# A change to a kernel

A Trainium2 kernel in raw Bass. Each change is traced through the code before it is run; then its result is given, and at the end why.

## The inputs

From the reference program:

~~~python
kernel_name = 'mk_vit_tower_d1_tok_img1024_r4_e47d9e'
~~~

The reference program's inputs, by name, type and shape:

~~~text
x: float32 [64, 3, 96, 96]
L0_tok_cls_token: float32 [1, 1, 256]
L0_tok_cls_pos_embedding: float32 [1, 1, 256]
L0_tok_ln1_g: float32 [768]
L0_tok_ln1_b: float32 [768]
L0_tok_W: float32 [768, 256]
L0_tok_bias: float32 [256]
L0_tok_ln2_g: float32 [256]
L0_tok_ln2_b: float32 [256]
L0_attn_Wqkv: float32 [256, 768]
L0_attn_bqkv: float32 [768]
L0_attn_Wout: float32 [256, 256]
L0_attn_bout: float32 [256]
L0_ffn_W1: float32 [1024, 256]
L0_ffn_b1: float32 [1024]
L0_ffn_W2: float32 [256, 1024]
L0_ffn_b2: float32 [256]
~~~

## The kernel

This version passes the check below. Parts that the changes do not touch are left out, as marked.

~~~python
from contextlib import ExitStack
import numpy as np
import concourse.bass as bass
from concourse import mybir
ALU = mybir.AluOpType
ACT = mybir.ActivationFunctionType
AX = mybir.AxisListType
F32 = mybir.dt.float32
BF16 = mybir.dt.bfloat16
B, CH, IMG, PS = 64, 3, 96, 16
HP = IMG // PS
TOK = HP * HP + 1
D = 256
NH, HD = 16, 16
F = 1024
PD = CH * PS * PS
KP = PD // 128
NT = B * TOK // 128
RL = B * TOK - 128 * NT
COLS = B * TOK
NP = B // 2
PW = 2 * TOK
K3 = 3 * TOK
# ... lines 24 to 30 stand in the diff
NW = F * D
def head_order():
    return [4 * r + 2 * c + e for c in range(2) for r in range(4) for e in range(2)]
def shape_constants():
    token = np.minimum(128 * np.arange(NT + 1)[None, :] + np.arange(128)[:, None], B * TOK - 1)
    pos = (token % TOK).astype(np.float32)
    inv = (1.0 / np.float32(10000.0) ** (np.arange(0, HD, 2, dtype=np.float32) / np.float32(HD))).astype(np.float32)
    ang = pos[:, :, None] * np.concatenate([inv, inv])
    cos, sin = np.cos(ang), np.sin(ang)
    sin[:, :, :HD // 2] *= -1
# ... lines 41 to 55 left out
FTAB = 128 + NH + 2 + 2 + 2 + TOK + D
NTAB = FTAB + 2 * (NT + 1) * HD
def live(t, n):
    return not isinstance(t, int) or 0 <= t < n
def steps(eng, body, first, last, end, begin=0):
    for s in range(begin, first):
        body(s, s % 2)
    with eng.Fori(first, last - 1, 2) as s:
        body(s, 0)
        body(s + 1, 1)
    for s in range(last, end):
        body(s, s % 2)
def vit_block(nc, a, out):
    with ExitStack() as ctx:
        def sb(name, shape, dt=F32):
            return ctx.enter_context(nc.sbuf_tensor(name, shape, dt))
        def sem(name):
            return ctx.enter_context(nc.semaphore(name))
        tab = sb("tab", [128, NTAB])
        ident = tab[:, 0:128]
        vmask_o, pmask_o = 128, 128 + NH
# ... lines 77 to 80 left out
        byp = sb("byp", [128, 2 * KP + 2])
        b1n, g1, b_v = byp[:, 0:KP], byp[:, KP:2 * KP], byp[:, 2 * KP:2 * KP + 2]
        wide = sb("wide", [128, 2 * D + F])
        g2, fb1, fb2 = wide[:, 0:D], wide[:, D:D + F], wide[:, D + F:2 * D + F]
        w_qk = sb("w_qk", [128, 2, 2 * D])
        w_v = sb("w_v", [128, 2, D])
        w_o = sb("w_o", [128, 2, D])
        w1t = sb("w1t", [128, 2, F], BF16)
        w2t = sb("w2t", [128, 8, D], BF16)
        pos_rows = sb("pos_rows", [K3, 5 * D], BF16)
        PE_ROWS, C_ROWS, QK_ROWS, O_ROWS = (0, D), (D, 2 * D), (2 * D, 4 * D), (4 * D, 5 * D)
        hot = sb("hot", [K3, COLS], BF16)
        onesf = sb("onesf", [128, 128])
        ones_c = sb("ones_c", [128, 1])
        nhalf = sb("nhalf", [128, 1])
        less_magic = sb("less_magic", [128, 1])
        identb = sb("identb", [128, 128], BF16)
        wabs = sb("wabs", [128, 2])
        wsc = sb("wsc", [128, 2])
# ... lines 100 to 107 stand in the diff
                n = int(np.prod(shape)) // (2 if dt == BF16 else 1)
                part = region[:, at:at + n]
                at += n
                if dt == BF16:
                    part = part.bitcast(BF16)
                if len(shape) > 1:
                    names = "abc"[:len(shape)]
                    sizes = {k: int(z) for k, z in zip(names, shape)}
                    part = part.rearrange(f"p ({' '.join(names)}) -> p {' '.join(names)}", **sizes)
                made.append(part)
            assert at <= region.shape[1], (at, region.shape)
            return made
        early = qkT[:, :, :].rearrange("p m c -> p (m c)")
        w_raw, offs, brow, bhi, bres, bmid = carve(early, [
            ([KP, D], F32), ([7 * D], F32), ([2 * D], F32), ([5 * D], BF16), ([5 * D], F32), ([5 * D], BF16)])
        cls0, cls1, b2n, bfix, qko = (offs[0:K3, a * D:b * D] for a, b in ((0, 1), (1, 2), (2, 3), (3, 4), (4, 7)))
        pix = ximg[:, :, :].rearrange("p t n -> p (t n)")
        GPX = 6 * PD
        w1, w2 = carve(pix[:, 0:GPX], [([2, F], F32), ([8, D], F32)])
        hd0, hd1, fq0, fq1, n2T0, n2T1 = carve(pix[:, 0:GPX], [
# ... lines 128 to 137 stand in the diff
            "cset crow bmix b_hi b_res b_mid b_done wg_done hot_done "
# ... lines 139 to 146 stand in the diff
        ).split()
        S = {n: sem(n) for n in names}
        ld_x = [sem(f"ld_x{t}") for t in range(NT + 1)]
        def cols(canvas, t, n):
            return canvas[:, :, bass.ds(128 * t, n)]
        def spread_row(v, n, parts=128):
            return bass.AP(v.tensor, v.offset, [[0, parts], [1, n]])
        def two(name, shape, dt=F32):
            return [sb(f"{name}{u}", shape, dt) for u in range(2)]
        xn = two("xn", [128, PD])
        xT = two("xT", [128, KP, 128])
        st = two("st", [128, 4, 6])
        mv = two("mv", [128, 4, 2])
# ... lines 160 to 165 stand in the diff
        qr = two("qr", [128, 2 * D])
        def rows(t):
            return RL if isinstance(t, int) and t == NT else 128
        def war(eng, s, t, behind=2):
            if not isinstance(t, int) or t >= behind:
                eng.wait_ge(S[s], t - behind + 1)
        def apart(eng, s, n):
            eng.wait_ge(s, n)
            eng.sem_inc(S["apart"], 1)
        ps_xT = bass.AP(ps, 0, [[4096, 128], [128, KP], [1, 128]])
        def ps_y(u):
# ... lines 177 to 199 stand in the diff
        def _(sp):
            def load_x(t):
                n = rows(t)
                sp.dma_start(ximg[0:n, t, :], a["x"][128 * t:128 * t + n, :]).then_inc(ld_x[t], 16)
            w_rows = a["W"].rearrange("(k p) n -> p k n", p=128)
            load_x(0)
            sp.dma_start(w_raw[:, 0:3, :], w_rows[:, 0:3, :]).then_inc(S["ld_w"], 16)
            sp.dma_start(offs[0:48, :], spread_row(a["offsets"], 7 * D, 48)).then_inc(S["ld_offs"], 16)
# ... lines 208 to 220 stand in the diff
                n = rows(t)
                sp.dma_start(flat_out[128 * t:128 * t + n, :], ob[t % 2][0:n, :]).then_inc(S[f"stored{t % 2}"], 16)
            sp.wait_ge(S["stored0"], 16 * (NT // 2 + 1))
            sp.wait_ge(S["stored1"], 16 * (NT // 2))
        @block.tensor
        def _(pe):
            pe.wait_ge(S["ld_w"], 32)
            pe.wait_ge(S["ld_byp"], 16)
            for k in range(KP):
                mm = pe.matmul(ps[0:K3, 6, 0:D], bass.AP(byp, k, [[2 * KP + 2, 128], [0, K3]]), w_raw[:, k, :],
# ... lines 231 to 236 stand in the diff
            def turn_pixels(t):
                pe.wait_ge(S["x_norm"], t + 1)
                war(pe, "x_evac", t, 1)
                n = rows(t)
                for k in range(KP):
                    mm = pe.transpose(ps_xT[:, k, 0:n], xn[t % 2][0:n, 128 * k:128 * k + 128], ident[0:n, 0:n])
                mm.then_inc(S["x_turned"], 1)
            def patch_product(t):
                pe.wait_ge(S["x_evac"], t + 1)
                war(pe, "y_mid", t)
                if t == 0:
                    pe.wait_ge(S["wg_done"], 1)
                n, dst = rows(t), ps_y(t % 2)
                for k in range(KP):
                    pe.matmul(dst[0:n, :], xT[t % 2][:, k, 0:n], w_in[:, k, :], start=(k == 0), stop=False)
                if t == 0:
                    pe.wait_ge(S["hot_done"], 1)
                    pe.wait_ge(S["b_done"], 1)
                add_rows(dst[0:n, :], t, C_ROWS).then_inc(S["y_ready"], 1)
# ... lines 256 to 264 stand in the diff
                mm.then_inc(S["h_turned"], 1)
            def qk_product(t):
                pe.wait_ge(S["h_canvas"], t + 1)
                war(pe, "qk_rot", t, 1)
                if t == 0:
                    pe.wait_ge(S["ld_qk"], 16)
# ... lines 271 to 277 stand in the diff
                war(pe, "qk_canvas", t, 1)
                n = rows(t)
                for k in range(4):
                    mm = pe.transpose(ps_qkT[:, k, 0:n], qr[t % 2][0:n, 128 * k:128 * k + 128], ident[0:n, 0:n])
                mm.then_inc(S["qk_turned"], 1)
            def patch_step(s):
# ... lines 284 to 287 left out
                if live(s - 1, NT + 1):
                    patch_product(s - 1)
                if live(s, NT + 1):
# ... lines 291 to 298 stand in the diff
            pe.wait_ge(S["x_evac"], NT + 1)
# ... lines 300 to 387 stand in the diff
                pe.wait_ge(S["g_stage"], t + 1)
                war(pe, "r_sum", t, 1)
                n = rows(t)
                for k in range(2):
                    pe.matmul(ps_z[0:n, :], aS[u][:, k, 0:n], w_o[:, k, :], start=(k == 0), stop=False)
                add_rows(ps_z[0:n, :], t, O_ROWS).then_inc(S["z_ready"], 1)
            def turn_n(t, u):
                pe.wait_ge(S["r_q"], t + 1)
                war(pe, "n_evac", t, 1)
                n = rows(t)
                for k in range(2):
                    mm = pe.transpose(ps_nT[:, k, 0:n], nq[u][0:n, 128 * k:128 * k + 128], identb[0:n, 0:n])
                mm.then_inc(S["n_turned"], 1)
            def up(t, u):
# ... lines 402 to 404 left out
                for j in range(2):
                    for k in range(2):
                        mm = pe.matmul(ps_f(u)[0:n, 512 * j:512 * j + 512], nT[u][:, k, 0:n],
                                       w1t[:, k, 512 * j:512 * j + 512], start=(k == 0), stop=(k == 1))
                mm.then_inc(S["f_ready"], 1)
            def turn_hidden(t, u):
# ... lines 411 to 413 left out
                for k in range(8):
                    mm = pe.transpose(ps_n2T[:, k, 0:n], fq[u][0:n, 128 * k:128 * k + 128], identb[0:n, 0:n])
                mm.then_inc(S["f_turned"], 1)
            def down(t, u):
# ... lines 418 to 420 left out
                for k in range(8):
                    mm = pe.matmul(ps_e[0:n, :], n2T[u][:, k, 0:n], w2t[:, k, :], start=(k == 0), stop=(k == 7))
                mm.then_inc(S["e_ready"], 1)
            def ffn_step(s, u):
# ... lines 425 to 429 left out
                    out_product(s, u)
                if live(s - 2, NT + 1):
                    turn_n(s - 2, u)
# ... lines 433 to 440 stand in the diff
            v.memset(onesf[:, :], 1.0)
            v.memset(ones_c[:, :], 1.0)
            v.memset(less_magic[:, :], -MAGIC)
            v.memset(nhalf[:, :], -0.5).then_inc(S["cset"], 1)
            def htile(t):
                return h[:, :, :].rearrange("p t d -> p (t d)")[:, bass.ds(D * t, D)]
# ... lines 447 to 476 left out
            def y_centre(t):
                n = rows(t)
                v.scalar_tensor_tensor(out=ymid[t % 2][0:n, :], in0=ps_y(t % 2)[0:n, :], scalar=mv[t % 2][0:n, 1, 0:1],
                                       in1=g2[0:n, :], op0=ALU.subtract, op1=ALU.mult).then_inc(S["y_mid"], 1)
            def h_first(t):
# ... lines 482 to 485 left out
                v.scalar_tensor_tensor(out=h[0:n, t, :], in0=ymid[t % 2][0:n, :], scalar=rs[t % 2][0:n, 1:2],
                                       in1=ps_pos[0:n, :], op0=ALU.mult, op1=ALU.add).then_inc(S["h_ready"], 1)
# ... lines 488 to 511 left out
            v.wait_ge(S["ld_offs"], 32)
            v.tensor_tensor(cls0, cls0, cls1, ALU.add).then_inc(S["bmix"], 1)
            v.scalar_tensor_tensor(out=b2n, in0=b2n, scalar=tcol(patch_o), in1=tab[0:K3, pe_o:pe_o + D],
                                   op0=ALU.mult, op1=ALU.add).then_inc(S["bmix"], 1)
            v.wait_ge(S["crow"], 1)
            v.tensor_tensor(bfix, ps[0:K3, 6, 0:D], bfix, ALU.add).then_inc(S["bmix"], 1)
            v.wait_ge(S["bmix"], 2)
            v.scalar_tensor_tensor(out=brow[0:K3, 0:D], in0=cls0, scalar=tcol(cls_o), in1=b2n,
                                   op0=ALU.mult, op1=ALU.add).then_inc(S["bmix"], 1)
            v.wait_ge(S["bmix"], 3)
            v.tensor_scalar(brow[0:K3, D:2 * D], bfix, tcol(patch_o), None, ALU.mult).then_inc(S["bmix"], 1)
            v.wait_ge(S["b_hi"], 1)
# ... lines 524 to 529 stand in the diff
            def rotate_cos(t):
                u = t % 2
                v.wait_ge(S["qk_ready"], t + 1)
                war(v, "qk_sum", t)
                n = rows(t)
                cosb = bass.AP(tab, cos_o + HD * t, [[NTAB, n], [0, nh], [1, HD]])
                v.tensor_tensor(qa[u][0:n, :].rearrange("p (h d) -> p h d", d=HD),
                                ps_qk[0:n, :].rearrange("p (h d) -> p h d", d=HD), cosb, ALU.mult)
            def rotate_sin(t):
# ... lines 539 to 542 left out
                v.tensor_tensor(qb[u][0:n, :].rearrange("p (h a i) -> p h a i", a=2, i=HD // 2), turned, sinb,
                                ALU.mult).then_inc(S["qk_rot"], 1)
# ... lines 545 to 573 left out
            leave_out(pos_rows[:, qo], bmid[0:K3, qo], 1, bres[0:K3, qo]).then_inc(S["b_done"], 1)
# ... lines 575 to 577 left out
            v.tensor_scalar(wsc[:, :], ps_w, 1.0 / NW, EPS, ALU.mult, ALU.max).then_inc(S["w_sc"], 1)
            v.wait_ge(S["w_sc"], 1)
            v.reciprocal(wrc[:, :], wsc[:, :]).then_inc(S["w_rc"], 1)
            def ternary(i, wf, wt):
                v.wait_ge(S["w_rc"], 1)
                v.tensor_scalar(wf[:, :, :], wf[:, :, :], wrc[:, i:i + 1], MAGIC, ALU.mult, ALU.add
# ... lines 584 to 586 left out
                v.tensor_scalar(wf[:, :, :], wf[:, :, :], -MAGIC, -1.0, ALU.add, ALU.max).then_inc(S["w_q"], 1)
                yield
                v.wait_ge(S["w_q"], 2 * i + 2)
                v.tensor_scalar(wt[:, :, :], wf[:, :, :], 1.0, None, ALU.min).then_inc(S["w_done"], 1)
                yield
            for _ in ternary(0, w1, w1t):
# ... lines 593 to 645 stand in the diff
                v.tensor_tensor(htile(t)[0:n], ps_z[0:n, :], htile(t)[0:n], ALU.add).then_inc(S["r_sum"], 1)
                yield
                apart(v, S["r_sum"], t + 1)
# ... lines 649 to 654 left out
                v.tensor_scalar(rs[u][0:n, 3:4], mv[u][0:n, 3, 1:2], EPS, None, ALU.add).then_inc(S["r_var"], 1)
                yield
            def normalise_tokens(t, u):
                v.wait_ge(S["r_rstd"], t + 1)
                n = rows(t)
                v.tensor_scalar(hn[u][0:n, :], htile(t)[0:n], mv[u][0:n, 3, 0:1], rs[u][0:n, 3:4],
                                ALU.subtract, ALU.mult).then_inc(S["r_norm"], 1)
            def quantise(x, i, src, dst, t, u, before, free=None):
# ... lines 663 to 674 left out
                v.reciprocal(sc[u][0:n, c + 2:c + 3], sc[u][0:n, c + 1:c + 2]).then_inc(S[f"{x}_rc"], 1)
# ... lines 676 to 686 left out
                v.tensor_scalar(dst[0:n, :], src[0:n, :], -MAGIC, None, ALU.add).then_inc(S[f"{x}_q"], 1)
                yield
            def finish(t, u):
# ... lines 690 to 695 left out
                v.scalar_tensor_tensor(out=ob[u][0:n, :], in0=ps_e[0:n, :], scalar=sc[u][0:n, 7:8],
                                       in1=htile(t)[0:n], op0=ALU.mult, op1=ALU.add).then_inc(S["e_out"], 1)
# ... lines 698 to 711 left out
        def _(act):
            act.dma_start(byp[:], a["by_partition"]).then_inc(S["ld_byp"], 16)
            act.dma_start(tab[:, 0:FTAB], a["table"][:, 0:FTAB]).then_inc(S["ld_tab"], 16)
            act.dma_start(w_raw[:, 3:6, :], a["W"].rearrange("(k p) n -> p k n", p=128)[:, 3:6, :]).then_inc(S["ld_w"], 16)
            act.dma_start(offs[48:112, :], spread_row(a["offsets"], 7 * D, 64)).then_inc(S["ld_offs"], 16)
            act.dma_start(wide[:, :], spread_row(a["rows"], 2 * D + F)).then_inc(S["ld_wide"], 16)
            act.dma_start(tab[:, FTAB:NTAB], a["table"][:, FTAB:NTAB]).then_inc(S["ld_rot"], 16)
            act.preload_act_table(ACT.Exp)
            def pixels_normal(t):
# ... lines 721 to 724 left out
                act.activation(xn[t % 2][0:n, :], ximg[0:n, t, :], ACT.Identity, bias=nmr[t % 2][0:n, 0:1],
                               scale=rs[t % 2][0:n, 0:1]).then_inc(S["x_norm"], 1)
            def pixels_out(t):
                act.wait_ge(S["x_turned"], t + 1)
                war(act, "y_ready", t)
                n = rows(t)
                act.activation(xT[t % 2][:, :, 0:n], ps_xT[:, :, 0:n], ACT.Copy).then_inc(S["x_evac"], 1)
            def h_normal(t):
                act.wait_ge(S["h_nmr"], t + 1)
                war(act, "h_turned", t)
                n = rows(t)
                act.activation(hn[t % 2][0:n, :], h[0:n, t, :], ACT.Identity, bias=nmr[t % 2][0:n, 1:2],
# ... lines 737 to 754 stand in the diff
                    qk_out(s - 6)
                if live(s, NT + 1):
                    pixels_out(s)
# ... lines 758 to 760 left out
            for k in range(KP):
                ins = act.activation(w_in[:, k, :], w_raw[:, k, :], ACT.Copy, scale=g1[:, k:k + 1])
            ins.then_inc(S["wg_done"], 1)
            pixels_out(0)
            qo, py = slice(2 * D, 5 * D), slice(0, 2 * D)
            act.wait_ge(S["bmix"], 5)
# ... lines 767 to 773 stand in the diff
            for s in range(1, NT - 2):
                patch_step(s)
            act.wait_ge(S["ld_f1"], 16)
            act.activation(w1t[:, :, :], w1[:, :, :], ACT.Abs, accum_out=wabs[:, 0:1]).then_inc(S["w_abs"], 1)
            patch_step(NT - 2)
            act.wait_ge(S["ld_f2"], 16)
# ... lines 780 to 819 stand in the diff
                war(act, "f_ready", t)
                n = rows(t)
                act.activation(nT[u][:, :, 0:n], ps_nT[:, :, 0:n], ACT.Copy).then_inc(S["n_evac"], 1)
            def hidden_scaled(t, u):
                act.wait_ge(S["f_ready"], t + 1)
                act.wait_ge(S["r_dsc"], t + 1)
                war(act, "f_q", t)
                n = rows(t)
                act.activation(hd[u][0:n, :], ps_f(u)[0:n, :], ACT.Copy, scale=sc[u][0:n, 3:4]
# ... lines 829 to 839 left out
            def hidden_out(t, u):
# ... lines 841 to 843 left out
                act.activation(n2T[u][:, :, 0:n], ps_n2T[:, :, 0:n], ACT.Copy).then_inc(S["f_evac"], 1)
# ... lines 845 to 853 left out
                if live(s - 2, NT + 1):
                    n_out(s - 2, u)
            steps(act, ffn_step, F_FIRST, F_LAST, NT + 6)
# ... lines 857 to 862 stand in the diff
                pool.tensor_tensor(rs[u][0:n, i:i + 1], rs[u][0:n, i:i + 1], nhalf[0:n, :], ALU.pow
                                   ).then_inc(S[done], 1)
            def add_rotated(t):
                u = t % 2
                pool.wait_ge(S["qk_rot"], t + 1)
                war(pool, "qk_turned", t)
                n = rows(t)
                pool.tensor_tensor(qr[u][0:n, :], qa[u][0:n, :], qb[u][0:n, :], ALU.add).then_inc(S["qk_sum"], 1)
            def shift(i, c, t, ready, done):
                pool.wait_ge(S[ready], t + 1)
                n = rows(t)
                pool.tensor_scalar(nmr[t % 2][0:n, i:i + 1], mv[t % 2][0:n, c, 0:1], rs[t % 2][0:n, c:c + 1], -1.0,
                                   ALU.mult, ALU.mult).then_inc(S[done], 1)
# ... lines 876 to 888 left out
            pool.wait_ge(S["ld_tab"], 16)
            pool.tensor_scalar(hot[:, :].rearrange("p (b t) -> p b t", t=TOK),
                               bass.AP(tab, hot_o, [[NTAB, K3], [0, B], [1, TOK]]), 1.0, None, ALU.mult
# ... lines 892 to 919 stand in the diff
                n = rows(t)
                if isinstance(t, int) and t < F_FIRST:
                    pool.wait_ge(S["o_canvas"], min(NP, (128 * t + 127) // PW + 1) if t < 2 else NP)
                pool.tensor_tensor(aS[u][:, :, 0:n], qkT[:, 0:2, bass.ds(128 * t, n)],
                                   bass.AP(ones_c, 0, [[1, 128], [0, 2], [0, n]]), ALU.mult
                                   ).then_inc(S["g_stage"], 1)
            def add_down_offset(t, u):
# ... lines 927 to 929 left out
                pool.tensor_tensor(ht, ht, fb2[0:n, :], ALU.add).then_inc(S["r_bias"], 1)
            def add_up_offset(t, u):
                pool.wait_ge(S["f_scaled"], t + 1)
                n = rows(t)
                pool.tensor_tensor(hd[u][0:n, :], hd[u][0:n, :], fb1[0:n, :], ALU.add).then_inc(S["f_bias"], 1)
# ... lines 935 to 983 left out
~~~

## The check

Each version is built for the chip and then run in the instruction-level simulator with its race detector on. The run must end, and the outputs must be finite and agree with the reference within bounds. A version can fail by a data race, a semaphore race, a deadlock, NaN or inf, wrong values, a read of memory that it has not written, or a refusal by the build. The simulator fills memory that was never written with NaN and refuses most reads of bytes that still belong to an earlier tile. The race detector takes semaphore waits and drains, with what follows from them, as order. Queue order serves between TensorE's matmuls and transposes, except in the row-tile case below; on another engine it does not order a compute instruction's write after an earlier compute instruction's read, whatever the distance. It also counts as data races, when nothing orders them, two engines on one PSUM bank and 32-partition quadrant, reads included; two matmuls from different row tiles of one tiling mode into one bank and quadrant; and two Pool instructions in which different Q7 cores both read or both write the same 16 partitions, the cores being counted from each operand's start partition. A wait on an engine's compute instruction covers its earlier compute instructions. Most reads of SBUF or PSUM bytes last written under another tensor's name are refused, padding included.

## Change 1, to the kernel above

~~~diff
--- before.py
+++ after.py
@@ -24,7 +24,8 @@
 SPAN = 64 + TOK
 V3 = 3 * TOK
 VW = HD + 1
-HG = 6
+HC = NH // 2
+VROW = 2 * HC * VW
 EPS = 1e-5
 MAGIC = 12582912.0
 QB = 127.0
@@ -100,8 +101,8 @@
         wrc = sb("wrc", [128, 2])
         ximg = sb("ximg", [128, NT + 1, PD])
         h = sb("h", [128, NT + 1, D])
-        hnT = sb("hnT", [128, 2, COLS])
-        qkT = sb("qkT", [128, 4, COLS])
+        qkT = sb("qkT", [128, 6, COLS])
+        vsc = nc.dram_tensor("vsc", (COLS + 16, VROW), F32, kind="Internal").ap()
         def carve(region, layout):
             at, made = 0, []
             for shape, dt in layout:
@@ -128,10 +129,11 @@
             ([F], F32), ([F], F32), ([F], BF16), ([F], BF16), ([8, 128], BF16), ([8, 128], BF16)])
         hd, fq, n2T = (hd0, hd1), (fq0, fq1), (n2T0, n2T1)
         later = carve(pix[:, GPX:NT * PD], 2 * [
-            ([2, PW], F32), ([2, 2, PW], F32), ([NH], F32), ([NH * TOK], F32), ([HG, 128], F32), ([2, 2, V3], F32),
-            ([2, NH * VW], F32), ([NH], F32), ([D], F32),
-            ([2, 128], F32), ([D], BF16), ([2, 128], BF16), ([8], F32), ([D], F32)])
-        qst, kst, mx, pr, pT, vds, vbd, rec, at, aS, nq, nT, sc, ob = zip(later[:14], later[14:])
+            ([NH, 64], F32), ([HC, 2, TOK], F32), ([NH], F32), ([NH], F32),
+            ([2, 128], F32), ([D], BF16), ([2, 128], BF16), ([8], F32), ([D], F32)]
+            + 4 * [([2, 2, HC * VW], F32)] + 4 * [([D], F32)])
+        pr, pT, mx, rec, aS, nq, nT, sc, ob = zip(later[:9], later[9:18])
+        vb, at = later[18:22], later[22:26]
         ps = ctx.enter_context(nc.psum_tensor("ps", [128, 8, 512], F32))
         names = (
             "apart ld_tab ld_rot ld_w ld_byp ld_offs ld_wide ld_qk ld_v ld_o ld_f1 ld_f2 "
@@ -139,8 +141,9 @@
             "x_stat x_aggr x_var x_rstd x_nmr x_norm x_turned x_evac y_ready pos_ready y_stat y_aggr y_var y_rstd y_mid h_ready "
             "h_stat h_aggr h_var h_rstd h_nmr h_norm h_turned h_canvas qk_ready qk_rot qk_sum qk_turned qk_canvas "
             "w_abs w_tot w_sc w_rc w_q w_done "
-            "a_init a_stage s_ready s_max s_sub s_exp p_turned bank5 p5_evac p_evac v_evac v_turned v_block "
-            "o_ready o_rec o_norm o_canvas "
+            "orow v_ready v_evac v_ones v_stored0 v_stored1 v_zero vb0 vb1 vb2 vb3 "
+            "a_init s_ready s_max s_sub s_exp p_turned4 p_turned5 p_evac4 p_evac5 "
+            "o_ready o_rec o_norm o_turned4 o_turned5 o_canvas4 o_canvas "
             "g_stage z_ready r_sum r_stat r_aggr r_var r_rstd r_norm r_amax r_xs r_rc r_dsc r_rnd r_q r_bias n_turned "
             "n_evac f_ready f_scaled f_bias f_gelu f_amax f_xs f_rc f_dsc f_rnd f_q f_turned f_evac e_ready e_out "
             "stored0 stored1"
@@ -160,6 +163,8 @@
         rs = two("rs", [128, 4])
         nmr = two("nmr", [128, 2])
         ymid = two("ymid", [128, D])
+        hnT = two("hnT", [128, 2, 128])
+        vt = two("vt", [128, 2, HC, VW])
         hn = two("hn", [128, D])
         qa = two("qa", [128, 2 * D])
         qb = two("qb", [128, 2 * D])
@@ -177,23 +182,26 @@
             return ps[:, (2, 7)[u], 0:D]
         ps_pos = ps[:, 3, 0:D]
         ps_hT = ps[:, 4, 0:D].rearrange("p (k c) -> p k c", k=2)
+        ps_v = ps[:, 4, D:2 * D]
         ps_qk = ps[:, 5, :]
         ps_qkT = ps[:, 6, :].rearrange("p (k c) -> p k c", k=4)
-        ps_s = bass.AP(ps, 0, [[4096, 128], [512, 4], [TOK, 4], [1, TOK]])
-        ps_pT = ps[:, 4, 0:5 * SPAN].rearrange("p (g c) -> p g c", c=SPAN)
-        ps_p5 = ps[:, 5, 0:SPAN]
-        ps_aT = ps[:, 5, 128:128 + 2 * SPAN].rearrange("p (m c) -> p m c", m=2)
-        ps_v = ps[:, 5, 352:352 + 2 * PW].rearrange("p (m c) -> p m c", m=2)
-        ps_vT = ps[:, 6, :]
+        ps_s = bass.AP(ps, 0, [[4096, SPAN], [512, 4], [TOK, 4], [1, TOK]])
         ps_w = ps[:, 0, 0:2]
-        ps_o = ps[:, 7, 0:NH * VW].rearrange("p (h c) -> p h c", c=VW)
+        O_AT = 4 * SPAN
+        def ps_pT(b):
+            return bass.AP(ps, 512 * b, [[4096, SPAN], [SPAN, 4], [64, 2], [1, TOK]])
+        def ps_aT(b):
+            return bass.AP(ps, 512 * b + O_AT, [[4096, 128], [64, 2], [1, TOK]])
+        def ps_o(u):
+            return ps[0:SPAN, 6 + u, 0:NH * VW].rearrange("p (h c) -> p h c", c=VW)
+        def tiles_of(p):
+            return (PW * p + PW - 1) // 128 + 1
         ps_z = ps[:, 0, 0:D]
         ps_nT = ps[:, 1, 0:128].bitcast(BF16).rearrange("p (k c) -> p k c", k=2)
         def ps_f(u):
             return bass.AP(ps, 1024 + 1024 * u, [[4096, 128], [1, F]])
         ps_n2T = ps[:, 6, :].bitcast(BF16).rearrange("p (k c) -> p k c", k=8)
         ps_e = ps[:, 7, 0:D]
-        A_FIRST, A_LAST = 6, NP
         F_FIRST, F_LAST = 8, NT
         block = ctx.enter_context(nc.Block())
         @block.sync
@@ -208,13 +216,35 @@
             load_x(1)
             sp.dma_start(w_qk[:], a["Wqk"].rearrange("(k p) n -> p k n", p=128)).then_inc(S["ld_qk"], 16)
             load_x(2)
-            for t in range(3, NT + 1):
+            sp.dma_start(w_o[:], a["Wo"].rearrange("(k p) n -> p k n", p=128)).then_inc(S["ld_o"], 16)
+            load_x(3)
+            sp.dma_start(w_v[:], a["Wv"].rearrange("(k p) n -> p k n", p=128)).then_inc(S["ld_v"], 16)
+            for t in range(4, NT + 1):
                 load_x(t)
-            sp.dma_start(w_v[:], a["Wv"].rearrange("(k p) n -> p k n", p=128)).then_inc(S["ld_v"], 16)
-            sp.dma_start(w_o[:], a["Wo"].rearrange("(k p) n -> p k n", p=128)).then_inc(S["ld_o"], 16)
-            sp.wait_ge(S["x_norm"], 6)
-            sp.dma_start(w1[:], a["W1"].rearrange("(k p) n -> p k n", p=128)).then_inc(S["ld_f1"], 16)
-            sp.dma_start(w2[:], a["W2"].rearrange("(k p) n -> p k n", p=128)).then_inc(S["ld_f2"], 16)
+            def store_values(t):
+                n = 128 if t < NT else RL + 16
+                sp.wait_ge(S["v_evac"], t + 1)
+                sp.dma_start(vsc[128 * t:128 * t + n, :], vt[t % 2][0:n, :, :, :].rearrange("p e g c -> p (e g c)")
+                             ).then_inc(S[f"v_stored{t % 2}"], 16)
+            def load_values(p):
+                if p < 4:
+                    sp.wait_ge(S["v_zero"], 1)
+                else:
+                    sp.wait_ge(S["o_ready"], p - 3)
+                for e in range(2):
+                    src = bass.AP(vsc.tensor, PW * p * VROW + e * HC * VW,
+                                  [[VROW, 48], [TOK * VROW, 2], [1, HC * VW]])
+                    sp.dma_start(vb[p % 4][64 * e:64 * e + 48, :, e, :], src).then_inc(S[f"vb{p % 4}"], 16)
+            for t in range(NT + 1):
+                store_values(t)
+                if t == 3:
+                    sp.wait_ge(S["x_norm"], 6)
+                    sp.dma_start(w1[:], a["W1"].rearrange("(k p) n -> p k n", p=128)).then_inc(S["ld_f1"], 16)
+                    sp.dma_start(w2[:], a["W2"].rearrange("(k p) n -> p k n", p=128)).then_inc(S["ld_f2"], 16)
+            sp.wait_ge(S["v_stored0"], 16 * (NT // 2 + 1))
+            sp.wait_ge(S["v_stored1"], 16 * (NT // 2))
+            for p in range(NP):
+                load_values(p)
             flat_out = out.rearrange("b t d -> (b t) d")
             for t in range(NT + 1):
                 sp.wait_ge(S["e_out"], t + 1)
@@ -231,6 +261,12 @@
                                start=(k == 0), stop=(k == KP - 1))
             mm.then_inc(S["crow"], 1)
             pe.wait_ge(S["ld_tab"], 16)
+            def out_offset():
+                pe.wait_ge(S["ld_o"], 16)
+                for k in range(2):
+                    mm = pe.matmul(ps[0:K3, 5, 0:D], bass.AP(byp, 2 * KP + k, [[2 * KP + 2, 128], [0, K3]]),
+                                   w_o[:, k, :], start=(k == 0), stop=(k == 1))
+                mm.then_inc(S["orow"], 1)
             def add_rows(dst, t, which, only=False):
                 a0, a1 = which
                 return pe.matmul(dst, hot[:, bass.ds(128 * t, rows(t))], pos_rows[:, a0:a1], start=only, stop=True)
@@ -256,9 +292,19 @@
             def position_rows(t):
                 war(pe, "h_ready", t, 1)
                 add_rows(ps_pos[0:rows(t), :], t, PE_ROWS, only=True).then_inc(S["pos_ready"], 1)
+            def value_product(t):
+                pe.wait_ge(S["h_canvas"], t + 1)
+                war(pe, "v_evac", t, 1)
+                if t == 0:
+                    pe.wait_ge(S["ld_v"], 16)
+                n = rows(t)
+                for k in range(2):
+                    mm = pe.matmul(ps_v[0:n, :], hnT[t % 2][:, k, 0:n], w_v[:, k, :], start=(k == 0), stop=(k == 1))
+                mm.then_inc(S["v_ready"], 1)
             def turn_h(t):
                 pe.wait_ge(S["h_norm"], t + 1)
                 war(pe, "h_canvas", t, 1)
+                war(pe, "v_evac", t, 2)
                 n = rows(t)
                 for k in range(2):
                     mm = pe.transpose(ps_hT[:, k, 0:n], hn[t % 2][0:n, 128 * k:128 * k + 128], ident[0:n, 0:n])
@@ -271,7 +317,7 @@
                     pe.wait_ge(S["b_done"], 2)
                 n = rows(t)
                 for k in range(2):
-                    pe.matmul(ps_qk[0:n, :], hnT[:, k, 128 * t:128 * t + n], w_qk[:, k, :], start=(k == 0), stop=False)
+                    pe.matmul(ps_qk[0:n, :], hnT[t % 2][:, k, 0:n], w_qk[:, k, :], start=(k == 0), stop=False)
                 add_rows(ps_qk[0:n, :], t, QK_ROWS).then_inc(S["qk_ready"], 1)
             def turn_qk(t):
                 pe.wait_ge(S["qk_sum"], t + 1)
@@ -291,8 +337,11 @@
                     turn_pixels(s)
                 if live(s - 4, NT + 1):
                     qk_product(s - 4)
+                    value_product(s - 4)
                 if live(s - 3, NT + 1):
                     turn_h(s - 3)
+                if s == 0:
+                    out_offset()
             for s in range(NT + 2):
                 patch_step(s)
             pe.wait_ge(S["w_abs"], 2)
@@ -300,88 +349,68 @@
             pe.matmul(ps_w, onesf[:, :], wabs[:, :], start=True, stop=True).then_inc(S["w_tot"], 1)
             for s in range(NT + 2, NT + 5):
                 patch_step(s)
-            def scores(p, u):
-                pe.wait_ge(S["a_stage"], p + 1)
+            def scores(p):
+                pe.wait_ge(S["qk_canvas"], tiles_of(p))
                 war(pe, "s_sub", p, 1)
                 for c in range(2):
                     for r in range(4):
                         for i in range(2):
-                            lhs = qst[u][32 * r:32 * r + 32, c, TOK * i:TOK * i + TOK]
-                            rhs = kst[u][32 * r:32 * r + 32, :, c, TOK * i:TOK * i + TOK]
-                            o0 = 2 * TOK * c
-                            dst = ps[64 * i:64 * i + TOK, r, o0:o0 + 2 * TOK].rearrange("p (e t) -> p e t", e=2)
-                            mm = pe.matmul(dst, lhs, rhs, start=True, stop=True)
+                            at0 = PW * p + TOK * i
+                            rhs = bass.AP(qkT, qkT[32 * r:32 * r + 32, 2 + c, at0:at0 + TOK].offset,
+                                          [[6 * COLS, 32], [2 * COLS, 2], [1, TOK]])
+                            dst = ps[64 * i:64 * i + TOK, r, 2 * TOK * c:2 * TOK * c + 2 * TOK]
+                            mm = pe.matmul(dst.rearrange("p (e t) -> p e t", e=2),
+                                           qkT[32 * r:32 * r + 32, c, at0:at0 + TOK], rhs, start=True, stop=True)
                 mm.then_inc(S["s_ready"], 1)
-            def values(p, u):
-                for m in range(2):
-                    for k in range(2):
-                        mm = pe.matmul(ps_v[:, m, :], w_v[:, k, 128 * m:128 * m + 128],
-                                       hnT[:, k, bass.ds(PW * p, PW)], start=(k == 0), stop=(k == 1))
-                return mm
-            def turn_probs(p, u):
+            def turn_probs(p, b):
                 pe.wait_ge(S["s_exp"], p + 1)
-                war(pe, "p_evac", p, 1)
-                for g in range(HG - 1):
-                    mm = pe.transpose(ps_pT[0:V3, g, :], pr[u][0:SPAN, V3 * g:V3 * g + V3], ident[0:SPAN, 0:SPAN])
-                mm.then_inc(S["p_turned"], 1)
-            def turn_last_probs(p, u):
-                return pe.transpose(ps_p5[0:TOK, :], pr[u][0:SPAN, V3 * (HG - 1):NH * TOK], ident[0:SPAN, 0:SPAN])
-            def turn_values(p, u):
-                pe.wait_ge(S["v_evac"], p + 1)
-                war(pe, "v_block", p, 1)
-                for i in range(2):
-                    for m in range(2):
-                        mm = pe.transpose(ps_vT[0:V3, D * i + 128 * m:D * i + 128 * m + 128], vds[u][:, m, i, :],
-                                          ident)
-                mm.then_inc(S["v_turned"], 1)
-            def attend(p, u):
-                pe.wait_ge(S["p_evac"], p + 1)
-                pe.wait_ge(S["v_block"], p + 1)
-                pe.wait_ge(S["p5_evac"], p + 1)
-                war(pe, "o_norm", p, 1)
-                for g in range(HG):
-                    n = 3 * VW if g < HG - 1 else VW
-                    k = V3 if g < HG - 1 else TOK
+                war(pe, f"p_evac{b}", p, 1)
+                for g in range(4):
+                    at0 = 2 * 64 * (4 * (b - 4) + g)
+                    flat = pr[p % 2][0:SPAN, :, :].rearrange("p h t -> p (h t)")
+                    mm = pe.transpose(ps[0:SPAN, b, SPAN * g:SPAN * g + SPAN], flat[:, at0:at0 + SPAN],
+                                      ident[0:SPAN, 0:SPAN])
+                mm.then_inc(S[f"p_turned{b}"], 1)
+            def turn_out(p, b):
+                pe.wait_ge(S["o_norm"], p + 1)
+                pe.wait_ge(S[f"p_evac{b}"], min(p + 2, NP))
+                war(pe, "o_canvas4" if b == 4 else "o_canvas", p, 1)
+                m = b - 4
+                pe.transpose(ps[:, b, O_AT:O_AT + SPAN], at[p % 4][0:SPAN, 128 * m:128 * m + 128],
+                             ident[0:SPAN, 0:SPAN]).then_inc(S[f"o_turned{b}"], 1)
+            def attend(p):
+                pe.wait_ge(S["p_evac4"], p + 1)
+                pe.wait_ge(S["p_evac5"], p + 1)
+                pe.wait_ge(S[f"vb{p % 4}"], 32 * (p // 4 + 1))
+                war(pe, "o_norm", p)
+                for g in range(HC):
                     for i in range(2):
-                        mm = pe.matmul(ps[64 * i:64 * i + TOK, 7, 3 * VW * g:3 * VW * g + n],
-                                       pT[u][0:k, g, 64 * i:64 * i + TOK],
-                                       vbd[u][0:k, i, 3 * VW * g:3 * VW * g + n], start=True, stop=True)
+                        rhs = vb[p % 4][0:SPAN, i, :, VW * g:VW * g + VW]
+                        dst = ps[64 * i:64 * i + TOK, 6 + p % 2, 2 * VW * g:2 * VW * g + 2 * VW]
+                        mm = pe.matmul(dst.rearrange("p (e c) -> p e c", e=2), pT[p % 2][0:SPAN, g, i, :], rhs,
+                                       start=True, stop=True)
                 mm.then_inc(S["o_ready"], 1)
-            def turn_out(p, u):
-                pe.wait_ge(S["o_norm"], p + 1)
-                for m in range(2):
-                    mm = pe.transpose(ps_aT[:, m, 0:SPAN], at[u][0:SPAN, 128 * m:128 * m + 128],
-                                      ident[0:SPAN, 0:SPAN])
-                return mm
-            def attention_step(s, u):
-                if live(s, NP) and not (isinstance(s, int) and s == 0):
-                    scores(s, u)
+            def attention_step(s):
+                if live(s, NP) and s > 0:
+                    scores(s)
+                if live(s - 3, NP):
+                    turn_out(s - 3, 5)
+                    turn_out(s - 3, 4)
+                if live(s - 2, NP):
+                    attend(s - 2)
                 if live(s - 1, NP):
-                    pe.wait_ge(S["v_evac"], s)
-                    pe.wait_ge(S["s_exp"], s)
-                if live(s - 2, NP):
-                    pe.wait_ge(S["p5_evac"], s - 1)
-                if live(s - 4, NP):
-                    pe.wait_ge(S["o_canvas"], s - 3)
-                if live(s, NP):
-                    mm = values(s, u)
-                if live(s - 1, NP):
-                    mm = turn_last_probs(s - 1, 1 - u)
-                if live(s - 3, NP):
-                    mm = turn_out(s - 3, 1 - u)
-                mm.then_inc(S["bank5"], 1)
-                if live(s - 1, NP):
-                    turn_probs(s - 1, 1 - u)
-                    turn_values(s - 1, 1 - u)
-                if live(s - 2, NP):
-                    attend(s - 2, u)
-            pe.wait_ge(S["a_init"], 2)
-            scores(0, 0)
+                    turn_probs(s - 1, 4)
+                    turn_probs(s - 1, 5)
+            pe.wait_ge(S["a_init"], 1)
+            scores(0)
             patch_step(NT + 5)
             patch_step(NT + 6)
-            pe.wait_ge(S["ld_v"], 16)
             pe.wait_ge(S["qk_canvas"], NT + 1)
-            steps(pe, attention_step, A_FIRST, A_LAST, NP + 1)
+            pe.wait_ge(S["v_evac"], NT + 1)
+            pe.wait_ge(S["qk_rot"], NT + 1)
+            pe.wait_ge(S["a_init"], 2)
+            for s in range(NP + 1):
+                attention_step(s)
             pe.wait_ge(S["ld_o"], 16)
             pe.wait_ge(S["w_done"], 2)
             def out_product(t, u):
@@ -433,8 +462,8 @@
                 if live(s - 5, NT + 1):
                     down(s - 5, 1 - u)
             ffn_step(0, 0)
-            attention_step(NP + 1, (NP + 1) % 2)
-            attention_step(NP + 2, (NP + 2) % 2)
+            attention_step(NP + 1)
+            attention_step(NP + 2)
             steps(pe, ffn_step, F_FIRST, F_LAST, NT + 6, begin=1)
         @block.vector
         def _(v):
@@ -524,6 +553,8 @@
             leave_out(bres[0:K3, py], bhi[0:K3, py], 0, brow[0:K3, :]).then_inc(S["b_res"], 1)
             v.wait_ge(S["b_mid"], 1)
             leave_out(pos_rows[:, py], bmid[0:K3, py], 1, bres[0:K3, py]).then_inc(S["b_done"], 1)
+            v.wait_ge(S["orow"], 1)
+            v.tensor_tensor(qko[:, 2 * D:3 * D], ps[0:K3, 5, 0:D], qko[:, 2 * D:3 * D], ALU.add).then_inc(S["bmix"], 1)
             v.wait_ge(S["b_hi"], 2)
             leave_out(bres[0:K3, qo], bhi[0:K3, qo], 0, qko).then_inc(S["b_res"], 1)
             nh = 2 * NH
@@ -593,53 +624,43 @@
                 pass
             patch_step(NT + 3)
             patch_step(NT + 4)
-            v.memset(ps[:, 0:4, :], 1.0)
-            v.memset(ps[:, 7, :], 1.0)
-            for u in range(2):
-                v.tensor_copy(vbd[u][:, :, :].rearrange("p i (h c) -> p i h c", c=VW)[:, :, :, HD],
-                              tab[:, vmask_o:vmask_o + NH].unsqueeze(1).to_broadcast([128, 2, NH])
-                              ).then_inc(S["a_init"], 1)
+            v.memset(ps[:, 0:4, 0:4 * TOK], 1.0).then_inc(S["a_init"], 1)
             patch_step(NT + 5)
             v.tensor_copy(identb[:, :], ident).then_inc(S["cset"], 1)
-            def soften(p, u):
+            def soften(p):
+                u = p % 2
                 v.wait_ge(S["s_ready"], p + 1)
-                v.tensor_reduce(mx[u][:, :].rearrange("p (r h) -> p r h", r=4), ps_s, AX.X, ALU.max
+                v.tensor_reduce(mx[u][0:SPAN, :].rearrange("p (r h) -> p r h", r=4), ps_s, AX.X, ALU.max
                                 ).then_inc(S["s_max"], 1)
                 v.wait_ge(S["s_max"], p + 1)
-                war(v, "p_turned", p)
-                v.tensor_tensor(pr[u][:, :].rearrange("p (r h t) -> p r h t", r=4, h=4), ps_s,
-                                mx[u][:, :].rearrange("p (r h) -> p r h", r=4).unsqueeze(3)
-                                .to_broadcast([128, 4, 4, TOK]), ALU.subtract).then_inc(S["s_sub"], 1)
-            def place_values(p, u):
-                v.wait_ge(S["v_turned"], p + 1)
-                war(v, "o_ready", p)
-                m = tab[0:V3, vmask_o:vmask_o + NH]
-                v.tensor_tensor(vbd[u][0:V3, :, :].rearrange("p i (h c) -> p i h c", c=VW)[:, :, :, 0:HD],
-                                ps_vT[0:V3, :].rearrange("p (i h c) -> p i h c", i=2, c=HD),
-                                bass.AP(m.tensor, m.offset, [[NTAB, V3], [0, 2], [1, NH], [0, HD]]), ALU.mult
-                                ).then_inc(S["v_block"], 1)
-            def normalise(p, u):
+                war(v, "p_turned5", p)
+                v.tensor_tensor(pr[u][0:SPAN, :, 0:TOK].rearrange("p (r h) t -> p r h t", r=4), ps_s,
+                                mx[u][0:SPAN, :].rearrange("p (r h) -> p r h", r=4).unsqueeze(3)
+                                .to_broadcast([SPAN, 4, 4, TOK]), ALU.subtract).then_inc(S["s_sub"], 1)
+            def normalise(p):
+                u = p % 2
                 v.wait_ge(S["o_ready"], p + 1)
-                v.reciprocal(rec[u][:, :].unsqueeze(2), ps_o[:, :, HD:VW]).then_inc(S["o_rec"], 1)
+                v.reciprocal(rec[u][0:SPAN, :].unsqueeze(2), ps_o(u)[:, :, HD:VW]).then_inc(S["o_rec"], 1)
                 v.wait_ge(S["o_rec"], p + 1)
-                if not isinstance(p, int) or p >= 2:
-                    v.wait_ge(S["bank5"], p + 2)
-                v.tensor_tensor(at[u][:, :].rearrange("p (h c) -> p h c", c=HD), ps_o[:, :, 0:HD],
-                                rec[u][:, :].unsqueeze(2).to_broadcast([128, NH, HD]), ALU.mult
+                war(v, "o_turned4", p, 4)
+                war(v, "o_turned5", p, 4)
+                v.tensor_tensor(at[p % 4][0:SPAN, :].rearrange("p (h c) -> p h c", c=HD), ps_o(u)[:, :, 0:HD],
+                                rec[u][0:SPAN, :].unsqueeze(2).to_broadcast([SPAN, NH, HD]), ALU.mult
                                 ).then_inc(S["o_norm"], 1)
-            def attention_step(s, u):
+            def attention_step(s):
+                if live(s - 3, NP):
+                    normalise(s - 3)
                 if live(s, NP):
-                    soften(s, u)
-                if live(s - 1, NP):
-                    place_values(s - 1, 1 - u)
-                if live(s - 2, NP):
-                    normalise(s - 2, u)
+                    soften(s)
+            v.wait_ge(S["v_zero"], 1)
+            attention_step(0)
+            v.wait_ge(S["qk_canvas"], NT + 1)
+            v.memset(ps[:, 6:8, 0:NH * VW], 1.0).then_inc(S["a_init"], 1)
             pieces = ternary(1, w2, w2t)
-            for s in range(5):
-                attention_step(s, s % 2)
-                if s >= 2:
+            for s in range(1, NP + 3):
+                attention_step(s)
+                if 2 <= s < 5:
                     next(pieces)
-            steps(v, attention_step, A_FIRST, A_LAST, NP + 2, begin=5)
             def residual(t, u):
                 n = rows(t)
                 v.wait_ge(S["z_ready"], t + 1)
@@ -737,18 +758,38 @@
                                scale=rs[t % 2][0:n, 2:3]).then_inc(S["h_norm"], 1)
             def h_out(t):
                 act.wait_ge(S["h_turned"], t + 1)
-                to_canvas(hnT, ps_hT, t, "h_canvas")
-            def to_canvas(canvas, src, t, done):
-                n = rows(t)
-                act.activation(cols(canvas, t, n), src[:, :, 0:n], ACT.Copy).then_inc(S[done], 1)
+                war(act, "v_ready", t)
+                n = rows(t)
+                act.activation(hnT[t % 2][:, :, 0:n], ps_hT[:, :, 0:n], ACT.Copy).then_inc(S["h_canvas"], 1)
+            def values_out(t):
+                act.wait_ge(S["v_ready"], t + 1)
+                act.wait_ge(S["h_turned"], min(t + 2, NT + 1))
+                if t < 2:
+                    act.wait_ge(S["v_ones"], 1)
+                else:
+                    act.wait_ge(S[f"v_stored{t % 2}"], 16 * (t // 2))
+                n = rows(t)
+                act.activation(vt[t % 2][0:n, :, :, 0:HD],
+                               ps_v[0:n, :].rearrange("p (g e d) -> p e g d", e=2, d=HD), ACT.Copy
+                               ).then_inc(S["v_evac"], 1)
             def qk_out(t):
                 act.wait_ge(S["qk_turned"], t + 1)
-                to_canvas(qkT, ps_qkT, t, "qk_canvas")
+                if t == 0:
+                    act.wait_ge(S["b_done"], 2)
+                n = rows(t)
+                at0 = 128 * t
+                act.activation(qkT[:, 0:2, at0:at0 + n], ps_qkT[:, 0:2, 0:n], ACT.Copy)
+                for e in range(2):
+                    ins = act.activation(qkT[:, 2 + 2 * e:4 + 2 * e, at0:at0 + n], ps_qkT[:, 2:4, 0:n], ACT.Copy,
+                                         scale=tab[:, pmask_o + e:pmask_o + e + 1])
+                ins.then_inc(S["qk_canvas"], 1)
             def patch_step(s):
                 if live(s, NT + 1):
                     pixels_normal(s)
                 if live(s - 4, NT + 1):
                     h_out(s - 4)
+                if live(s - 5, NT + 1):
+                    values_out(s - 5)
                 if live(s - 3, NT + 1):
                     h_normal(s - 3)
                 if live(s - 6, NT + 1):
@@ -767,7 +808,7 @@
             act.activation(bhi[0:K3, py], brow[0:K3, :], ACT.Copy).then_inc(S["b_hi"], 1)
             act.wait_ge(S["b_res"], 1)
             act.activation(bmid[0:K3, py], bres[0:K3, py], ACT.Copy).then_inc(S["b_mid"], 1)
-            act.wait_ge(S["ld_offs"], 32)
+            act.wait_ge(S["bmix"], 6)
             act.activation(bhi[0:K3, qo], qko, ACT.Copy).then_inc(S["b_hi"], 1)
             act.wait_ge(S["b_res"], 2)
             act.activation(bmid[0:K3, qo], bres[0:K3, qo], ACT.Copy).then_inc(S["b_mid"], 1)
@@ -780,40 +821,32 @@
             act.activation(w2t[:, :, :], w2[:, :, :], ACT.Abs, accum_out=wabs[:, 1:2]).then_inc(S["w_abs"], 1)
             for s in range(NT - 1, NT + 7):
                 patch_step(s)
-            def values_out(p, u):
-                war(act, "v_turned", p)
-                for m in range(2):
-                    src = ps_v[:, m, :]
-                    src = bass.AP(src.tensor, src.offset, [[4096, 128], [TOK, 2], [0, 3], [1, TOK]])
-                    ins = act.activation(vds[u][:, m, :, :].rearrange("p i (r t) -> p i r t", r=3), src, ACT.Identity,
-                                         bias=b_v[:, m:m + 1])
-                ins.then_inc(S["v_evac"], 1)
-            def last_probs_out(p, u):
+            def attended_out(p, b):
+                act.wait_ge(S[f"o_turned{b}"], p + 1)
+                act.wait_ge(S[f"p_turned{b}"], min(p + 3, NP))
+                at0 = PW * p
+                act.activation(qkT[:, b - 4, at0:at0 + PW].rearrange("p (i t) -> p i t", i=2), ps_aT(b), ACT.Copy
+                               ).then_inc(S["o_canvas4" if b == 4 else "o_canvas"], 1)
+            def probs_out(p, b):
+                act.wait_ge(S[f"p_turned{b}"], p + 1)
                 war(act, "o_ready", p)
-                act.activation(pT[u][0:TOK, HG - 1, 0:SPAN], ps_p5[0:TOK, :], ACT.Copy).then_inc(S["p5_evac"], 1)
-            def probs_out(p, u):
-                act.wait_ge(S["p_turned"], p + 1)
-                act.activation(pT[u][0:V3, 0:HG - 1, 0:SPAN], ps_pT[0:V3], ACT.Copy).then_inc(S["p_evac"], 1)
-            def exponentials(p, u):
+                g0 = 4 * (b - 4)
+                act.activation(pT[p % 2][0:SPAN, g0:g0 + 4, :, :], ps_pT(b), ACT.Copy).then_inc(S[f"p_evac{b}"], 1)
+            def exponentials(p):
                 act.wait_ge(S["s_sub"], p + 1)
-                act.activation(pr[u][:, :], pr[u][:, :], ACT.Exp, scale=HD ** -0.5).then_inc(S["s_exp"], 1)
-            def attended_out(p, u):
-                dst = qkT[:, 0:2, bass.ds(PW * p, PW)].rearrange("p m (i t) -> p m i t", i=2)
-                src = bass.AP(ps, 5 * 512 + 128, [[4096, 128], [SPAN, 2], [64, 2], [1, TOK]])
-                act.activation(dst, src, ACT.Copy).then_inc(S["o_canvas"], 1)
-            def attention_step(s, u):
-                act.wait_ge(S["bank5"], s + 1)
+                x = pr[p % 2][0:SPAN, :, 0:TOK]
+                act.activation(x, x, ACT.Exp, scale=HD ** -0.5).then_inc(S["s_exp"], 1)
+            def attention_step(s):
+                if live(s - 3, NP):
+                    attended_out(s - 3, 4)
+                    attended_out(s - 3, 5)
+                if live(s - 1, NP):
+                    probs_out(s - 1, 4)
+                    probs_out(s - 1, 5)
                 if live(s, NP):
-                    values_out(s, u)
-                if live(s - 1, NP):
-                    last_probs_out(s - 1, 1 - u)
-                if live(s - 3, NP):
-                    attended_out(s - 3, 1 - u)
-                if live(s - 1, NP):
-                    probs_out(s - 1, 1 - u)
-                if live(s, NP):
-                    exponentials(s, u)
-            steps(act, attention_step, A_FIRST, A_LAST, NP + 3)
+                    exponentials(s)
+            for s in range(NP + 3):
+                attention_step(s)
             act.preload_act_table(ACT.Gelu)
             def n_out(t, u):
                 act.wait_ge(S["n_turned"], t + 1)
@@ -857,6 +890,9 @@
         @block.gpsimd
         def _(pool):
             pool.wait_ge(S["cset"], 1)
+            for u in range(2):
+                ins = pool.memset(vt[u][:, :, :, :], 1.0)
+            ins.then_inc(S["v_ones"], 1)
             def inverse_root(i, t, u, ready, done):
                 pool.wait_ge(S[ready], t + 1)
                 n = rows(t)
@@ -892,28 +928,14 @@
                                ).then_inc(S["hot_done"], 1)
             for s in range(NT + 4):
                 patch_step(s)
-            def stage_pair(p, u):
-                if isinstance(p, int) and p < 2:
-                    pool.wait_ge(S["x_norm"], NT)
-                    pool.wait_ge(S["qk_canvas"], 2)
-                war(pool, "s_ready", p)
-                pool.tensor_tensor(qst[u][:, :, :], qkT[:, 0:2, bass.ds(PW * p, PW)],
-                                   bass.AP(ones_c, 0, [[1, 128], [0, 2], [0, PW]]), ALU.mult)
-                kc = qkT[:, 2:4, bass.ds(PW * p, PW)]
-                m = tab[:, pmask_o:pmask_o + 2]
-                for e in range(2):
-                    ins = pool.tensor_tensor(kst[u][:, e, :, :], kc,
-                                             bass.AP(m.tensor, m.offset + e, [[NTAB, 128], [0, 2], [0, PW]]), ALU.mult)
-                ins.then_inc(S["a_stage"], 1)
-            def stage_step(s, u):
-                if live(s, NP):
-                    stage_pair(s, u)
-            stage_step(0, 0)
-            stage_step(1, 1)
+            pool.wait_ge(S["x_norm"], NT)
+            for u in range(4):
+                pool.memset(vb[u][:, :, :, :], 0.0)
+            for u in range(2):
+                ins = pool.memset(pr[u][:, :, :], 0.0)
+            ins.then_inc(S["v_zero"], 1)
             patch_step(NT + 4)
             patch_step(NT + 5)
-            pool.wait_ge(S["qk_canvas"], NT + 1)
-            steps(pool, stage_step, A_FIRST, A_LAST, NP, begin=2)
             pool.wait_ge(S["ld_wide"], 16)
             def gather(t, u):
                 war(pool, "z_ready", t)
~~~

### Trace

1. Hunks in order.
- Constants: HC=8, VROW=272.
- `hnT` canvas removed; `qkT` goes from 4 to 6 channels; DRAM `vsc` is [2384, 272].
- `later` is re-carved: `pr` padded to 64 per head, `vb` ×4, `at` ×4.
- New semaphores. `hnT` and `vt` become two-buffer tensors.
- PSUM: `ps_v` in bank 4, `ps_pT`/`ps_aT` in banks 4 and 5, `ps_o` in 6 and 7.
- SP: reordered loads, value stores to DRAM, value loads to `vb`.
- PE: `out_offset` (bank 5), `value_product`, new `scores`, `turn_probs`, `turn_out`, `attend`.
- DVE: offset sum (`bmix` 6), narrower memsets, `soften`, `normalise`.
- ACT: `values_out`, masked `qk_out`, new evacuations.
- Pool: memsets of `vt`, `vb`, `pr`; staging removed.

2. Space. Removing `hnT` frees 18944 B and `qkT` grows by 18944 B. New `hnT` adds 2048 B and `vt` adds 2·1088 = 2176 B. Total in bytes:
- tab 4204, byp 56, wide 6144, w_qk 4096, w_v and w_o 4096, w1t and w2t 8192: 26788.
- pos_rows 2560, hot 4736, onesf 512, identb 256, small columns 36: 34888.
- ximg 58368, h 19456, qkT 56832: 169544.
- `w_in`, whose declaration is not printed, at most 6·256·4 = 6144: 175688.
- xn and xT 12288, st/mv/rs/nmr 304, ymid 2048, hnT 2048, vt 2176, hn 2048, qa/qb/qr 12288: 208888.

The Trainium skill's SBUF page gives about 208 KiB, 212992 B, as usable. The sum fits with about 4 KB over, more than padding of the small tensors needs.

3. Carve of `later`: 12·768 = 9216 elements are available. One set is 1024+592+16+16+256+128+128+8+256 = 2424, two make 4848. `vb` is 4·544 = 2176 and `at` 1024. The total is 8048. There are nine entries per set, which matches `later[:9]`, `later[9:18]`, `[18:22]`, `[22:26]`. Semaphores come to about 135, below the 256 on the core, of which some are reserved.

4. Output offset. PE writes bank 5 rows 0..110 after `ld_o`, and SP issues `w_o` with no printed wait before it. DVE waits `orow` 1 and adds into `qko[:, 2D:3D]`, making `bmix` 6. ACT waits 6 before `bhi`; DVE's `leave_out` waits `b_hi` 2. Does `ps_qk` overwrite bank 5 early? `qk_product(0)` waits `b_done` 2, after the DVE read. Cycle check: PE reaches `out_offset` in step 0 after `x_norm` 1, and ACT has `pixels_out(0)` before its wait. Since softmax weights sum to one, adding b_v·Wo per token equals the old bias on values. No cycle and the arithmetic holds.

5. Does `qk_out` overwrite the `early` region while it is in use? `early` spans elements 0..6400, channels 0 to 2. At t=0 ACT waits `b_done` 2, after the last reads of bres and bmid. The `w_raw` reads are covered through `wg_done` → `y_ready` → … → `qk_turned`. Ordered.

6. Bank 4 in the patch phase. PE step s runs `value_product(s-4)` then `turn_h(s-3)`. `turn_h(t)` needs `h_canvas`≥t and `v_evac`≥t-1. `values_out(t-1)` waits `h_turned`≥t+1, so it reads after `turn_h(t)`; `value_product(t)` waits `v_evac`≥t and `h_canvas`≥t+1. PE and ACT never overlap in bank 4. At t=2: `v_evac`≥1 comes from ACT step 5, which needs `v_ready` 1 and `h_turned` 2, both from PE step 4. Last: `values_out(18)` waits `h_turned` min(20,19)=19. `hnT[t%2]` is rewritten after `v_ready`≥t-1, which covers the earlier `qk_product(t-2)` too.

7. `vt` and `vsc`. For t=2, ACT waits `v_stored0` 16; for t=18, 144 = nine stores (0..16). Store t follows `v_evac` t+1, so no two pending increments can meet one wait. The pause at t=3 for `x_norm` 6 clears at ACT step 5. The final store covers rows 2304..2383 from `vt[0]` rows 0..79; rows 64..79 hold tile 16's finite values. Final waits are 160 and 144. `load_values(31)` reads up to row 2331+47 = 2378, written. Suspected unwritten DRAM closes.

8. `vb`. Pool memsets all 128 partitions after `x_norm` 18; SP waits `v_zero` before p<4, and `o_ready`≥p-3 afterwards, so `attend(p-4)` is done. PE waits 32·(p//4+1), the full count of both DMAs; the next pair cannot be issued earlier. Partitions 37..47 hold a neighbouring token's values: are they counted? `pr` columns 37..63 are zeroed and never rewritten (`[:, :, 0:TOK]`), so transposed rows 37..63 are zero times finite. The ones column is multiplied by zero as well. The other head's half is zero in `vb`. Denominators are right.

9. Indices. `head_order` places (c,r,e) at 128c+32r+16e for head 4r+2c+e; `ps_s` reads bank r, slot 2c+e, the same head. Keys for e sit in channels 2+2e+c; rhs starts at 2+c with step 2·COLS. Row length 6·COLS matches. Transpose chunk g holds heads 2g and 2g+1 at rows 0 and 64; `values_out` splits (g e d) the same way, and `attend` writes columns 34g+17e. Bank use is 404+101 = 505 ≤ 512. Each row tile r has its own bank.

10. `scores` reads `qkT` directly. `tiles_of(0)`=1, `tiles_of(1)`=147//128+1=2, `tiles_of(31)`=19. `attended_out(p)` overwrites q columns only of pair p, after `scores(p)`. `gather` waits `o_canvas` 2, 4, then 32; ACT increments `o_canvas4` before `o_canvas`, so both halves are covered.

11. Banks 4 and 5 in attention. PE: `turn_out(p-2)`, `turn_probs(p)`, then `turn_out(p-1)`. `attended_out(p-2)` waits `p_turned`≥p+1, after `turn_probs(p)`. `turn_out(p-1)` waits `p_evac`≥p+1 and `o_canvas`≥p-1, so both ACT reads are over. `turn_probs(p)` waits `p_evac`≥p, and `turn_out(p-2)` already required `attended_out(p-3)`. Ends: `turn_out(31)` needs `p_evac` min(33,32)=32; `attended_out(31)` needs min(34,32)=32.

12. Deadlock trial at step s. PE `turn_out(s-3)` needs `normalise(s-3)`, which precedes `soften(s)` on DVE and needs `attend(s-3)` from PE step s-1. `turn_probs(s-1)` needs `exponentials(s-1)` from ACT step s-1, behind `attended_out(s-4)`, met by PE step s-1. `scores(s)` needs `soften(s-1)`. No loop. At the start, `soften(0)` needs `s_ready` 1 (after `a_init` 1) and `v_zero`; DVE then waits `qk_canvas` 19, which PE reaches through steps NT+5 and NT+6 before asking `a_init` 2.

13. DVE writes after own reads. `mx` is rewritten after `s_ready` p+1, which required `s_sub`≥p. `rec` is rewritten after `o_ready` p+1, which required `o_norm`≥p-1. `pr` waits `p_turned5`≥p-1. `at[p%4]` waits both `o_turned` at p-3. Gap rows 37..63 of banks 0..3, 6 and 7 are memset to 1.0, so exp and reciprocal stay finite. The memset of banks 6 and 7 follows `qk_canvas` 19, past ACT's last bank 6 read and DVE's bank 7 reads.

14. Handover. PE step 32 waits `s_exp` 32, so bank 0 is free for `out_product(0)`. `ps_f(1)` in banks 4 and 5 follows `n_evac`, after ACT's last `attended_out`. `next(pieces)` still runs three times.

15. No fault was met. The riskiest new access is the sharing of banks 4 and 5 by probabilities and outputs, closed by `pe.wait_ge(S[f"p_evac{b}"], min(p + 2, NP))` together with ACT's `min(p + 3, NP)`. The remaining doubt is the SBUF total, which depends on unprinted declarations. The forecast is a pass.

Verdict before the run: it passes the check (chance of passing: 86 in 100).

### Result

The version passed the check. It also gave the right result on a Trainium2 chip.

## Why change 1 passed

A near version deadlocked:

~~~text
DeadlockException: Deadlock detected!
simulate(): machine quiescent with 21 timeline(s) still parked — deadlock:
  core 0 I-285: parked on SemWait { wait: SyncWait { sync_type: semaphore, id: 126, ant_name: Some("x_norm"), wait_mode: sem_ge_imm, wait_value: Some(2), wait_reg: None }, receive_overhead_ns: 12 }
  core 0 I-3305: parked on SemWait { wait: SyncWait { sync_type: semaphore, id: 156, ant_name: Some("orow"), wait_mode: sem_ge_imm, wait_value: Some(1), wait_reg: None }, receive_overhead_ns: 7 }
[cut]
~~~

From that version to this one:

~~~diff
--- before.py
+++ after.py
@@ -341,5 +341,5 @@
                 if live(s - 3, NT + 1):
                     turn_h(s - 3)
-                if s == 1:
+                if s == 0:
                     out_offset()
             for s in range(NT + 2):
~~~

The easiest place to break was the start-up chain for the output offset. ACT now stops at `act.wait_ge(S["bmix"], 6)` before `patch_step(1)`, the source of `x_norm` 2. The sixth `bmix` increment comes from the DVE after `v.wait_ge(S["orow"], 1)`, and `orow` comes only from PE's `out_offset()`.

In the passing version `if s == 0:` puts that call at the end of PE's step 0. In the printed lines PE has then needed from another compute engine only `x_norm` 1 for `turn_pixels(0)`; its other waits up to there are for loads, the last of them `ld_o`, whose load waits on no engine in the printed lines. So `orow` rises, `bmix` reaches 6, and ACT goes on to `pixels_normal(1)`.

With `if s == 1:` the call stands behind `turn_pixels(1)`, which waits for `x_norm` 2. That closes a loop: PE waits for ACT, ACT for `bmix` 6, the DVE for `orow`, and `orow` for PE. The message prints two links, `x_norm` at 2 and `orow` at 1. That I-285 is PE's and I-3305 the DVE's is likely, since it names no engine. ACT's wait is not in the printed part.

The deciding rule comes from the code: each engine meets its waits in program order, and no increment of `orow` exists elsewhere. The chip run of the passing version was also right; no chip run of the near version is shown.

The trace in hindsight. The forecast was right. Step 4 decided it: it placed `out_offset` "in step 0 after `x_norm` 1", put ACT's `pixels_out(0)` before the `bmix` 6 wait, and found no cycle. It did not say that one step later would close one, and step 15 ranked the sharing of banks 4 and 5 as the riskiest access instead. The near run shows how tight the `orow` placement is. Step 2 recounts to 208888 bytes against 212992, with an assumed size for `w_in`, whose declaration is not printed; the result settles that the kernel fits. Step 14's order and step 12's deadlock trial are borne out by the run.

To carry over. When a new product on one engine feeds a start-up wait on another, check that every wait ahead of it in its own queue can be met without the work that stands behind that start-up wait.
